# A change to a kernel

A Trainium2 kernel in raw Bass. Each change is traced through the code before it is run; then its result is given, and at the end why.

## The inputs

From the reference program:

~~~python
kernel_name = 'mk_cond_resid_d2_seqx_r2_4dc504'
~~~

The reference program's inputs, by name, type and shape:

~~~text
x: float32 [8, 1024, 512]
itok_B_0_8: int32 [8]
condB_tauraws: float32 [8]
cond_256: float32 [8, 128]
condB_bn2: float32 [8]
cond_1024: float32 [8, 512]
L0_cond_W1: float32 [10, 512, 128]
L0_cond_b1: float32 [10, 128]
L0_cond_W2: float32 [10, 128, 512]
L0_cond_b2: float32 [10, 512]
L0_cond_gamma: float32 [10, 512]
L0_cond_beta: float32 [10, 512]
L1_cond_tau_ctx: float32 []
L1_cond_Wg: float32 [512, 1024]
L1_cond_bg: float32 [512]
L1_cond_Wn1: float32 [128, 512]
L1_cond_bn1: float32 [128]
L1_cond_Wsoma: float32 [512, 512]
L1_cond_bsoma: float32 [512]
L1_cond_Wtemp: float32 [512, 512]
L1_cond_btemp: float32 [512]
L1_cond_Wout: float32 [512, 512]
L1_cond_gamma: float32 [512]
L1_cond_beta: float32 [512]
~~~

## The kernel

This version passes the check below. Parts that the changes do not touch are left out, as marked.

~~~python
import concourse.bass as bass
from concourse import mybir
from contextlib import ExitStack
P = 128
BATCHES, SEQ, C = 8, 1024, 512
A = 128
D = 8
LANGS = 10
TOK = 512
TILES = BATCHES * SEQ // TOK
NB = TOK // P
NC = C // P
L = 32
NI = P // L
NQ = 4
NH = D // NQ
SPANS = TOK // L
LEVELS = 10
EPS = 1e-5
HC = C // 2
PIECES = NB * NH * 2
AT_DBITS = 0
AT_DMASK = AT_DBITS + 5 * L
AT_QBITS = AT_DMASK + L
AT_QMASK = AT_QBITS + 5 * 32
AT_TBITS = AT_QMASK + 32
AT_RBITS = AT_TBITS + 5 * L
AT_IMASK = AT_RBITS + 5
BITS = AT_IMASK + NI
AL_JD, AL_Q, AL_ROW, AL_CTX = 0, 1, 3, 11
ALS = 12
def cond_resid_kernel(nc, x, xc, ids, w1, w2, b1, b2, g0, be0, wg, wn1, wsoma, wtemp, wout, wn2,
                      bg, g1, be1, cols, taus, bn2, blend, eye, bits, out):
    F = mybir.dt.float32
    R = mybir.dt.float32r
    ALU = mybir.AluOpType
    ACT = mybir.ActivationFunctionType
    AX = mybir.AxisListType
    out_tiles = out.rearrange("b (h t) c -> (b h) t c", t=TOK)
    ctx = ExitStack()
    with ctx:
        def sb(name, shape, dt=F):
            return ctx.enter_context(nc.sbuf_tensor(name, shape, dt))
        def bank(name):
            return ctx.enter_context(nc.psum_tensor(name, [P, 512], F))
        def sem(name):
            return ctx.enter_context(nc.semaphore(name))
        Wg = [sb(f"Wg_{p}", [P, 2 * NC, C], R) for p in ("hi", "lo")]
        Wn1 = [sb(f"Wn1_{p}", [P, NC, A], R) for p in ("hi", "lo")]
        Wsoma = [sb(f"Wsoma_{p}", [P, NC, C], R) for p in ("hi", "lo")]
        Wtemp = [sb(f"Wtemp_{p}", [P, NC, C], R) for p in ("hi", "lo")]
        Wout = sb("Wout", [P, NC, C])
# ... lines 53 to 77 left out
        x1 = [sb(f"x1_{n}", [P, NB, C]) for n in range(2)]
        x1T = [sb(f"x1T_{p}", [P, NC, TOK], R) for p in ("hi", "lo")]
        seq = [sb(f"seq_{p}", [P, NC, TOK], R) for p in ("hi", "lo")]
        Arep = sb("Arep", [P, NB * NI, NH, L])
        Bm = sb("Bm", [P, NB, NI, D])
        g = sb("g", [P, 2, C])
        U = sb("U", [P, 4, NI, HC])
# ... lines 85 to 88 left out
        V = [sb(f"V_{n}", [P, C]) for n in range(2)]
        T_sb = [hid, sb("T_sb", [P, C])]
        soma = sb("soma", [P, NC, TOK])
        stats0, stats1 = ([V[n][:, at:at + 6 * NB].rearrange("p (b s) -> p b s", s=6) for n in range(2)]
                          for at in (128, 160))
        mv0 = sb("mv0", [P, NB, 2])
        mv1 = sb("mv1", [P, NB, 2])
        rows4 = sb("rows4", [P, 4, NB])
        rstd0, rstd1, minus_half, ema_last = (rows4[:, n, :] for n in range(4))
        g_dram = nc.dram_tensor("g_spans", [2, L, NI * C], F, kind="Internal").ap()
        x1_dram = nc.dram_tensor("x1_tiles", [2, P, NB * C], F, kind="Internal").ap()
        stage = [soma[:, :, :], res, T_sb[1][:, :].rearrange("p (n m) -> p n m", n=NC)]
        spare = Arep[:, :, :, :].rearrange("p b h t -> p (b h t)")
        con = spare[:, 0:BITS]
# ... lines 103 to 109 left out
        blend_x = ema.rearrange("p n t -> p (n t)")[:, 0:3 * NC * P].rearrange("p (a n c) -> p a n c", a=3, n=NC)
        chan = [bank(f"chan{n}") for n in range(3)]
        tokp = [bank(f"tokp{n}") for n in range(2)]
        Tp = [bank(f"Tp{n}") for n in range(2)]
# ... lines 114 to 122 left out
        x1_stored = sem("x1_stored")
        g_stored = sem("g_stored")
        grep_in = [sem(f"grep_in{n}") for n in range(2)]
        stored = sem("stored")
        names = {"h": 1, "temp": 4, "n1": 1, "soma": 4, "trx": 4, "tt": 4, "out": 4, "y": 4, "wg": 4,
                 "m": 1, "mrep": 1, "S": 2, "Uused": PIECES // 2, "T": 4}
        full = {n: sem(f"{n}_full") for n in names}
        blend_spread = sem("blend_spread")
        split_hi = sem("split_hi")
        h_ready, gate_ready, h1_ready, soma_ready = sem("h_ready"), sem("gate_ready"), sem("h1_ready"), sem("soma_ready")
        msig_ready, sig_ready, x1hi_ready = sem("msig_ready"), sem("sig_ready"), sem("x1hi_ready")
        T_ready, thi_ready, out_copied, emahi_ready = sem("T_ready"), sem("thi_ready"), sem("out_copied"), sem("emahi_ready")
        scaled_ready = sem("scaled_ready")
        setup_exp = sem("setup_exp")
        split_lo = [sem(f"split_lo{n}") for n in range(5)]
        setup_step = sem("setup_step")
        blend_ready = sem("blend_ready")
        tables_ready = sem("tables_ready")
        sg_ready, ln1_step = sem("sg_ready"), sem("ln1_step")
        y_ready, ln0_step, x1_ready = sem("y_ready"), sem("ln0_step"), sem("x1_ready")
        m_pre, m_ready, Bm_ready, mrep_ready, A_ready = sem("m_pre"), sem("m_ready"), sem("Bm_ready"), sem("mrep_ready"), sem("A_ready")
        pre_ready, g_ready, U_ready, V_ready = sem("pre_ready"), sem("g_ready"), sem("U_ready"), sem("V_ready")
        ema_ready, last_kept, emalo_ready = sem("ema_ready"), sem("last_kept"), sem("emalo_ready")
        x1lo_ready, tlo_ready = sem("x1lo_ready"), sem("tlo_ready")
        half_ready = sem("half_ready")
        rstd0_ready, rstd1_ready = sem("rstd0_ready"), sem("rstd1_ready")
        res_ready = sem("res_ready")
        whole_ready, xb2_ready, xbeta_ready, x1b_ready = sem("whole_ready"), sem("xb2_ready"), sem("xbeta_ready"), sem("x1b_ready")
        def upto(per_tile, tile, j):
            return tile * per_tile + (j + 1)
        def run_slots(eng, slot, first=-1):
            pairs = (TILES - 2) // 2
            for k in range(first, 1):
                slot(k, k & 1, False, k >= 0, True, (k - 1) // 2)
            if first < 1:
                with eng.Fori(0, pairs) as r:
                    slot(r * 2 + 1, 1, True, True, True, r)
                    slot(r * 2 + 2, 0, True, True, True, r)
            for k in range(2 * pairs + 1, TILES + 1):
                slot(k, k & 1, True, k < TILES, k + 1 < TILES, (k - 1) // 2)
        chan_order = [("trx", 0, b) for b in range(1, 4)] + [("temp", -1, e) for e in range(4)] \
            + [("soma", 0, e) for e in range(4)] + [("trx", 1, 0)]
        tok_tail = [("n1", 0, 0)] + [("wg", 0, b) for b in range(4)] + [("tt", 0, b) for b in range(4)]
        tok_order = [("h", 1, 0)] + [item for b in range(4) for item in (("out", -1, b), ("y", 1, b))] + tok_tail
        tok_order_first = [("h", 1, 0)] + [("y", 1, b) for b in range(4)] + tok_tail
        read_by = {"h": h_ready, "temp": sg_ready, "n1": h1_ready, "soma": soma_ready, "trx": x1lo_ready,
                   "tt": tlo_ready, "out": out_copied, "y": y_ready, "wg": pre_ready}
        def tok_order_of(k):
            return tok_order_first if isinstance(k, int) and k <= 0 else tok_order
        def bank_of(order, banks, name, j):
            at = [n for n, (s, _, i) in enumerate(order) if (s, i) == (name, j)][0]
            return banks[at % len(banks)]
        def wait_bank(pe, order, banks, k, name, j):
            at = [n for n, (s, _, i) in enumerate(order) if (s, i) == (name, j)][0]
            while True:
                at -= len(banks)
                if at < 0:
                    at += len(order)
                    k = k - 1
                s, ahead, i = order[at]
                tile = k + ahead
                if isinstance(k, int):
                    if k < -1:
                        return
                    if not 0 <= tile < TILES:
                        continue
                pe.wait_ge(read_by[s], upto(names[s], tile, i))
                return
        block = ctx.enter_context(nc.Block())
        @block.sync
        def _(sp):
            def load_language(batch):
                one = sp.value_load(lang[0:1, bass.ds(batch, 1)], min_val=0, max_val=LANGS - 1)
                sp.dma_start(W1[:, :, :], w1[bass.ds(one, 1)].rearrange("a (n p) m -> p (a n) m", p=P)).then_inc(ld_lang, 16)
                sp.dma_start(W2[:, :], w2[bass.ds(one, 1)].rearrange("a p m -> p (a m)")).then_inc(ld_lang, 16)
                sp.dma_start(b1_col[:, :], b1[bass.ds(one, 1)].rearrange("a (p m) -> p (a m)", p=P)).then_inc(ld_lang, 16)
                for row, src in ((b2_row, b2), (gamma0_row, g0), (beta0_row, be0)):
                    sp.dma_start(row[:, :], src[bass.ds(one, 1)].to_broadcast([P, C])).then_inc(ld_lang, 16)
            def load_split(n, src, dst):
                sp.dma_start(dst, src.rearrange("(n p) m -> p n m", p=P)).then_inc(ld_split[n], 16)
            def load_x(tile):
                sp.dma_start(x_t[:, :, :], x[bass.ds(tile, 1)].rearrange("a (n p) c -> p (a n) c", p=P)).then_inc(ld_x, 16)
            def load_xT(tile):
                sp.dma_start(xT[:, :, :], xc[bass.ds(tile, 1)].rearrange("a (n p) t -> p (a n) t", p=P)).then_inc(ld_xT, 16)
# ... lines 207 to 224 left out
            def second_loads():
                sp.wait_ge(full["h"], 1)
                load_xT(1)
                sp.wait_ge(split_lo[1], 1)
                load_split(3, wg[C:2 * C], stage[0])
                sp.wait_ge(x1_ready, NB)
                load_x(1)
                sp.wait_ge(split_lo[2], 1)
                load_split(4, wtemp, stage[1])
                sp.dma_start(Wout[:, :, :], wout.rearrange("(n p) m -> p n m", p=P)).then_inc(ld_wout, 16)
                sp.dma_start(x1_dram[0], x1[0][:, :, :].rearrange("p b c -> p (b c)")).then_inc(x1_stored, 16)
            def slot(k, odd, has_prev, has_cur, has_next, r):
                if not has_prev:
                    second_loads()
                elif has_next:
                    if odd:
                        load_language(r + 1)
                    sp.wait_ge(U_ready, upto(PIECES, k - 1, 3 * PIECES // 4 - 1))
                    load_x(k + 1)
                    sp.wait_ge(U_ready, upto(PIECES, k - 1, PIECES - 1))
                    load_xT(k + 1)
                if has_prev:
                    if has_next:
                        sp.wait_ge(full["h"], upto(1, k + 1, 0))
                    else:
                        sp.wait_ge(U_ready, upto(PIECES, k - 1, PIECES - 1))
                    sp.dma_start(x1_back[:, :, :].rearrange("p b c -> p (b c)"), x1_dram[odd ^ 1]).then_inc(ld_back, 16)
                def store_result():
                    for b in range(NB):
                        sp.wait_ge(res_ready, upto(4, k - 1, b))
                        sp.dma_start(out_tiles[bass.ds(k - 1, 1), b * P:(b + 1) * P, :].rearrange("a p c -> p (a c)"),
                                     res[:, b, :]).then_inc(stored, 16)
                if not has_cur:
                    store_result()
                if has_cur:
                    for b in range(NB):
                        sp.wait_ge(g_ready, upto(4, k, b))
                        sp.dma_start(g_dram[b % 2].rearrange("s (i c) -> i s c", i=NI), g[:, b % 2, :]).then_inc(g_stored, 16)
                        if b == 1 and has_prev:
                            store_result()
                        sp.wait_ge(g_stored, 16 * upto(4, k, b))
                        sp.dma_start(grep[b % 2][:, :, :].rearrange("p i c -> p (i c)"),
                                     g_dram[b % 2].unsqueeze(0).to_broadcast([NQ, L, NI * C])).then_inc(grep_in[b % 2], 16)
                if has_next:
                    sp.wait_ge(x1_stored, 16 * upto(1, k, 0))
                    sp.dma_start(x1_dram[odd ^ 1], x1[odd ^ 1][:, :, :].rearrange("p b c -> p (b c)")).then_inc(x1_stored, 16)
            first_loads()
            run_slots(sp, slot, first=0)
            sp.wait_ge(stored, 16 * NB * TILES)
            sp.wait_ge(x1_stored, 16 * TILES)
        @block.gpsimd
        def _(pool):
            nc.gpsimd.memset(minus_half, -0.5).then_inc(half_ready, 1)
            pool.wait_ge(half_ready, 1)
            def slot(k, odd, has_prev, has_cur, has_next, r):
                if has_cur:
                    for n in range(NC):
                        if n == 0:
                            if has_prev:
                                pool.wait_ge(full["Uused"], upto(PIECES // 2, k - 1, PIECES // 2 - 1))
                            pool.wait_ge(x1lo_ready, upto(4, k, NB - 1))
                        if n == 0 and not has_prev:
                            pool.wait_ge(blend_spread, 1)
                        nc.gpsimd.tensor_tensor(ema[:, n, :], x1T[0][:, n, :].bitcast(F), x1T[1][:, n, :].bitcast(F),
                                                ALU.add).then_inc(whole_ready, 1)
                if has_next:
                    pool.wait_ge(ld_x, 16 * upto(1, k + 1, 0))
                    if odd:
                        pool.wait_ge(ld_lang, 96 * (r + 2))
                    for b in range(NB):
                        if has_prev:
                            pool.wait_ge(g_ready, upto(4, k - 1, b))
                            if b == 0:
                                pool.wait_ge(x1_stored, 16 * upto(1, k - 1, 0))
                        nc.gpsimd.tensor_tensor(x1[odd ^ 1][:, b, :], x_t[:, b, :], b2_row[:, :], ALU.add).then_inc(xb2_ready, 1)
                    for b in range(NB):
                        pool.wait_ge(xb2_ready, upto(4, k + 1, b))
                        nc.gpsimd.tensor_tensor(x_t[:, b, :], x_t[:, b, :], beta0_row[:, :], ALU.add).then_inc(xbeta_ready, 1)
                if has_prev:
                    pool.wait_ge(ld_back, 16 * upto(1, k - 1, 0))
                    if isinstance(k, int):
                        pool.wait_ge(ld_rows, 16 * 4)
                    for b in range(NB):
                        nc.gpsimd.tensor_tensor(x1_back[:, b, :], x1_back[:, b, :], beta1_row[:, :], ALU.add).then_inc(x1b_ready, 1)
                    pool.wait_ge(ln1_step, upto(13, k - 1, 8))
                    nc.gpsimd.tensor_tensor(rstd1, rstd1, minus_half, ALU.pow).then_inc(rstd1_ready, 1)
                if has_next:
                    pool.wait_ge(ln0_step, upto(13, k + 1, 8))
                    nc.gpsimd.tensor_tensor(rstd0, rstd0, minus_half, ALU.pow).then_inc(rstd0_ready, 1)
                    if not has_cur:
                        pool.wait_ge(split_hi, 2)
                        nc.gpsimd.tensor_tensor(Wsoma[1][:, :, :], stage[0], Wsoma[0][:, :, :].bitcast(F),
                                                ALU.subtract).then_inc(split_lo[1], 1)
                if has_prev:
                    for b in range(NB):
                        pool.wait_ge(scaled_ready, upto(4, k - 1, b))
                        pool.wait_ge(x1b_ready, upto(4, k - 1, b))
                        nc.gpsimd.tensor_tensor(res[:, b, :], res[:, b, :], x1_back[:, b, :], ALU.add).then_inc(res_ready, 1)
            run_slots(pool, slot)
        @block.scalar
        def _(act):
            def split(n, stage_n, dst):
                act.wait_ge(ld_split[n], 16)
                nc.scalar.activation(dst, stage[stage_n], ACT.Identity).then_inc(split_hi, 1)
            def slot(k, odd, has_prev, has_cur, has_next, r):
                def high(name, tile, b, ps, dst, ready):
                    act.wait_ge(full[name], upto(4, tile, b))
                    nc.scalar.activation(dst[0][:, :, b * P:(b + 1) * P],
                                         ps[:, :].rearrange("p (n t) -> p n t", n=NC),
                                         ACT.Identity).then_inc(ready, 1)
                def soma_gelu(e):
                    act.wait_ge(full["soma"], upto(4, k, e))
                    nc.scalar.activation(soma[:, e, :], bank_of(chan_order, chan, "soma", e)[:, :], ACT.Gelu,
                                         bias=col[:, 1 + e:2 + e]).then_inc(soma_ready, 1)
                def x1_high(tile, b):
                    high("trx", tile, b, bank_of(chan_order, chan, "trx", b), x1T, x1hi_ready)
                def trace_high(b):
                    high("tt", k, b, bank_of(tok_order, tokp, "tt", b), seq, thi_ready)
                if has_cur:
                    for b in range(1, NB):
                        x1_high(k, b)
                for e in range(NC):
                    if has_prev:
                        ps = bank_of(chan_order, chan, "temp", e)
                        act.wait_ge(full["temp"], upto(4, k - 1, e))
                        nc.scalar.activation(ps[:, :], ps[:, :], ACT.Sigmoid, bias=col[:, 5 + e:6 + e]).then_inc(gate_ready, 1)
                if has_next:
                    act.wait_ge(full["h"], upto(1, k + 1, 0))
                    nc.scalar.activation(hid[:, :], bank_of(tok_order_of(k), tokp, "h", 0)[:, :], ACT.Relu,
                                         bias=b1_col[:, :]).then_inc(h_ready, 1)
                if has_cur:
                    for n in range(NC):
                        act.wait_ge(ema_ready, upto(4, k, n))
                        nc.scalar.activation(seq[0][:, n, :], ema[:, n, :], ACT.Identity).then_inc(emahi_ready, 1)
                if has_prev:
                    for b in range(NB):
                        act.wait_ge(full["out"], upto(4, k - 1, b))
                        nc.scalar.activation(res[:, b, :], bank_of(tok_order_of(k), tokp, "out", b)[:, :],
                                             ACT.Identity).then_inc(out_copied, 1)
                if has_cur:
                    if not has_prev:
                        split(3, 0, Wg[0][:, NC:2 * NC, :])
                    act.wait_ge(full["n1"], upto(1, k, 0))
                    nc.scalar.activation(hid[:, :], bank_of(tok_order_of(k), tokp, "n1", 0)[:, :], ACT.Gelu,
                                         bias=col[:, 0:1]).then_inc(h1_ready, 1)
                    if not has_prev:
                        act.wait_ge(split_lo[3], 1)
                    soma_gelu(0)
                    act.wait_ge(m_pre, upto(1, k, 0))
                    nc.scalar.activation(m_nat, m_nat, ACT.Sigmoid).then_inc(msig_ready, 1)
                if has_prev:
                    act.wait_ge(rstd1_ready, upto(1, k - 1, 0))
                    for b in range(NB):
                        act.wait_ge(ln1_step, upto(13, k - 1, 9 + b))
                        nc.scalar.activation(res[:, b, :], res[:, b, :], ACT.Identity, scale=rstd1[:, b:b + 1]).then_inc(scaled_ready, 1)
                def open_gate(b):
                    act.wait_ge(pre_ready, upto(4, k, b))
                    nc.scalar.activation(g[:, b % 2, :], g[:, b % 2, :], ACT.Sigmoid).then_inc(sig_ready, 1)
                def trace(b):
                    act.wait_ge(full["T"], upto(4, k, b))
                    nc.scalar.activation(T_sb[b % 2][:, :], Tp[b % 2][:, :], ACT.Identity).then_inc(T_ready, 1)
                if has_cur:
                    for b in range(3):
                        open_gate(b)
                        if b == 0 and not has_prev:
                            split(4, 1, Wtemp[0][:, :, :])
                    trace(0)
                    open_gate(3)
                    soma_gelu(1)
                    trace(1)
                    soma_gelu(2)
                    trace_high(0)
                    trace(2)
                    trace_high(1)
                    soma_gelu(3)
                    trace(3)
                    trace_high(2)
                if has_next:
                    if not has_cur:
                        split(0, 2, Wn1[0][:, :, :])
                        split(1, 0, Wsoma[0][:, :, :])
                        split(2, 1, Wg[0][:, 0:NC, :])
                    x1_high(k + 1, 0)
                if has_cur:
                    trace_high(3)
            act.wait_ge(ld_small, 96)
            nc.scalar.activation(alpha[:, 0, :], alpha[:, 0, :], ACT.Exp).then_inc(setup_exp, 1)
            act.wait_ge(blend_ready, 1)
            nc.scalar.activation(blend_c, blend_c, ACT.Exp).then_inc(setup_exp, 1)
            act.wait_ge(blend_spread, 1)
            for hh in range(NH):
                nc.scalar.activation(w_qs[:, hh, :], Tp[hh][:, :], ACT.Identity)
            nc.scalar.activation(w_jd[:, :], smp[:, :], ACT.Identity).then_inc(setup_exp, 1)
            run_slots(act, slot)
        @block.vector
        def _(dve):
            steps = [0]
            def link(ins):
                steps[0] += 1
                ins.then_inc(setup_step, 1)
                dve.wait_ge(setup_step, steps[0])
            V_ = nc.vector
            def split(n, stage_n, dst):
                dve.wait_ge(split_hi, n + 1)
                V_.tensor_tensor(dst[1], stage[stage_n], dst[0].bitcast(F), ALU.subtract).then_inc(split_lo[n], 1)
            def small_tables():
                dve.wait_ge(ld_small, 96)
                link(V_.tensor_reduce(blend_s, blend_c, AX.X, ALU.max))
                V_.tensor_tensor(blend_c, blend_c, blend_s.unsqueeze(2).to_broadcast([P, NC, D]), ALU.subtract).then_inc(blend_ready, 1)
                dve.wait_ge(setup_exp, 1)
                link(V_.tensor_scalar(alpha[:, 0, :], alpha[:, 0, :], 1.0, None, ALU.add))
                link(V_.reciprocal(alpha[:, 0, :], alpha[:, 0, :]))
                V_.tensor_copy(alpha_ctx[:, :], alpha[:, 0, AL_CTX:AL_CTX + 1])
                dve.wait_ge(setup_exp, 2)
                link(V_.tensor_reduce(blend_s, blend_c, AX.X, ALU.add))
                link(V_.reciprocal(blend_s, blend_s))
                link(V_.tensor_tensor(blend_c, blend_c, blend_s.unsqueeze(2).to_broadcast([P, NC, D]), ALU.mult))
                for hh in range(NH):
                    for n in range(NC):
                        V_.tensor_copy(blend_x[:, hh, n, :].rearrange("p (q s) -> p q s", q=NQ),
                                       blend_c[:, n, hh * NQ:(hh + 1) * NQ].unsqueeze(2).to_broadcast([P, NQ, L]))
                for n in range(NC):
                    last = V_.tensor_copy(blend_x[:, 2, n, :].rearrange("p (j d) -> p j d", d=D),
                                          blend_c[:, n, :].unsqueeze(1).to_broadcast([P, SPANS, D]))
                last.then_inc(blend_ready, 1)
            def decay_tables():
                def bits_at(at, width):
                    return con[:, at:at + 5 * width].rearrange("p (n t) -> p n t", n=5)
                for n in range(1, LEVELS):
                    link(V_.tensor_tensor(alpha[:, n, :], alpha[:, n - 1, :], alpha[:, n - 1, :], ALU.mult))
                link(V_.tensor_scalar(alpha_1, alpha, 1.0, None, ALU.subtract))
                V_.tensor_tensor(factors[:, :, 0, :], bits_at(AT_TBITS, L),
                                 alpha_1[:, 0:5, AL_JD].unsqueeze(2).to_broadcast([P, 5, L]), ALU.mult)
                V_.tensor_tensor(factors[:, :, 1:3, :], bits_at(AT_DBITS, L).unsqueeze(2).to_broadcast([P, 5, NH, L]),
                                 alpha_1[:, 0:5, AL_Q:AL_Q + NH].unsqueeze(3).to_broadcast([P, 5, NH, L]), ALU.mult)
                V_.tensor_tensor(factors[:, :, 3, :], bits_at(AT_QBITS, 32),
                                 alpha_1[:, 5:10, AL_JD].unsqueeze(2).to_broadcast([P, 5, 32]), ALU.mult)
                link(V_.tensor_tensor(factors_s, alpha_1[:, 0:5, AL_ROW:AL_ROW + D],
                                      con[:, AT_RBITS:AT_RBITS + 5].unsqueeze(2).to_broadcast([P, 5, D]), ALU.mult))
                power, power_s = factors[:, 0, :, :], factors_s[:, 0, :]
                V_.tensor_scalar(power, power, 1.0, None, ALU.add)
                link(V_.tensor_scalar(power_s, power_s, 1.0, None, ALU.add))
                for n in range(1, 5):
                    V_.scalar_tensor_tensor(power, factors[:, n, :, :], 1.0, power, ALU.add, ALU.mult)
                    link(V_.scalar_tensor_tensor(power_s, factors_s[:, n, :], 1.0, power_s, ALU.add, ALU.mult))
                V_.tensor_tensor(Dpow[:, :, :], power[:, 1:3, :],
                                 con[:, AT_DMASK:AT_DMASK + L].unsqueeze(1).to_broadcast([P, NH, L]), ALU.mult)
                V_.tensor_tensor(Qpow, power[:, 3, :], con[:, AT_QMASK:AT_QMASK + 32], ALU.mult)
                link(V_.tensor_scalar(Tpow, power[:, 0, :], alpha[:, 0, AL_JD:AL_JD + 1], None, ALU.mult))
                V_.tensor_tensor(Epow[:, :, :].rearrange("p x (i t) -> p (x i) t", t=L), Qpow.unsqueeze(2).to_broadcast([P, 32, L]),
                                 Tpow.unsqueeze(1).to_broadcast([P, 32, L]), ALU.mult)
                V_.tensor_tensor(Rpow[:, :, :], power_s.unsqueeze(1).to_broadcast([P, NI, D]),
                                 con[:, AT_IMASK:AT_IMASK + NI].unsqueeze(2).to_broadcast([P, NI, D]),
                                 ALU.mult).then_inc(tables_ready, 1)
                dve.wait_ge(tables_ready, 1)
            def slot(k, odd, has_prev, has_cur, has_next, r):
                new = x1[odd ^ 1]
                def low(tile, b, ps, dst, hi_ready, ready):
                    dve.wait_ge(hi_ready, upto(4, tile, b))
                    at = slice(b * P, (b + 1) * P)
                    V_.tensor_tensor(dst[1][:, :, at], ps[:, :].rearrange("p (n t) -> p n t", n=NC),
                                     dst[0][:, :, at].bitcast(F), ALU.subtract).then_inc(ready, 1)
                def context(n):
                    if odd and n == 0:
                        dve.wait_ge(last_kept, upto(1, k - 1, 0))
                    dve.wait_ge(whole_ready, upto(4, k, n))
                    V_.tensor_tensor_scan(ema[:, n, :], alpha_ctx[:, 0:1].to_broadcast([P, TOK]), ema[:, n, :],
                                          ema_last[:, n:n + 1] if odd else 0.0, ALU.mult, ALU.add).then_inc(ema_ready, 1)
                def x1_low(tile, b):
                    low(tile, b, bank_of(chan_order, chan, "trx", b), x1T, x1hi_ready, x1lo_ready)
                def trace_low(b):
                    low(k, b, bank_of(tok_order, tokp, "tt", b), seq, thi_ready, tlo_ready)
                if has_cur:
                    for b in range(1, NB):
                        x1_low(k, b)
                if has_cur and not has_prev:
                    split(0, 2, [w[:, :, :] for w in Wn1])
                    split(2, 1, [w[:, 0:NC, :] for w in Wg])
                for e in range(NC):
                    if has_prev:
                        dve.wait_ge(gate_ready, upto(4, k - 1, e))
                        V_.tensor_tensor(soma[:, e, :], bank_of(chan_order, chan, "temp", e)[:, :], soma[:, e, :],
                                         ALU.mult).then_inc(sg_ready, 1)
                    if has_cur and e:
                        context(e - 1)
                if has_cur:
                    context(NC - 1)
                    for n in range(NC):
# ... lines 513 to 515 left out
                def input_statistics(b):
                    dve.wait_ge(y_ready, upto(4, k + 1, b))
                    V_.bn_stats(stats0[odd][:, b, :], new[:, b, :]).then_inc(ln0_step, 1)
                for b in range(NB):
# ... lines 520 to 522 left out
                    if has_next:
                        dve.wait_ge(full["y"], upto(4, k + 1, b))
                        dve.wait_ge(xb2_ready, upto(4, k + 1, b))
                        V_.tensor_tensor(new[:, b, :], bank_of(tok_order_of(k), tokp, "y", b)[:, :], new[:, b, :],
                                         ALU.add).then_inc(y_ready, 1)
                        if b:
# ... lines 529 to 531 left out
                if has_next:
                    input_statistics(NB - 1)
                if has_cur and not has_prev:
                    split(3, 0, [w[:, NC:2 * NC, :] for w in Wg])
                if has_prev:
# ... lines 537 to 547 left out
                if has_next:
# ... lines 549 to 553 left out
                    V_.tensor_scalar(rstd0, mv0[:, :, 1], EPS, None, ALU.add).then_inc(ln0_step, 1)
                if has_cur:
                    dve.wait_ge(full["m"], upto(1, k, 0))
                    V_.tensor_tensor(m_nat, smp[:, 0:NB * D].rearrange("p (b d) -> p b d", b=NB),
                                     bn2_row[:, :].unsqueeze(1).to_broadcast([P, NB, D]), ALU.add).then_inc(m_pre, 1)
# ... lines 559 to 562 left out
                def input_normed():
                    dve.wait_ge(rstd0_ready, upto(1, k + 1, 0))
                    for b in range(NB):
                        dve.wait_ge(ln0_step, upto(13, k + 1, 9 + b))
                        dve.wait_ge(xbeta_ready, upto(4, k + 1, b))
                        V_.scalar_tensor_tensor(new[:, b, :], new[:, b, :], rstd0[:, b:b + 1], x_t[:, b, :],
                                                ALU.mult, ALU.add).then_inc(x1_ready, 1)
                if has_cur:
                    dve.wait_ge(msig_ready, upto(1, k, 0))
                    V_.tensor_scalar(m_nat, m_nat, 0.5, None, ALU.add).then_inc(m_ready, 1)
                if has_next:
                    input_normed()
                if has_cur:
                    dve.wait_ge(m_ready, upto(1, k, 0))
                    V_.tensor_tensor(Bm[:, :, :, :], m_nat.unsqueeze(2).to_broadcast([P, NB, NI, D]),
                                     Rpow[:, :, :].unsqueeze(1).to_broadcast([P, NB, NI, D]), ALU.mult).then_inc(Bm_ready, 1)
                    def products(b, hh):
                        for c in range(2):
                            n = 4 * b + 2 * hh + c
                            if b == 0 and hh == 0 and c == 0:
                                dve.wait_ge(A_ready, upto(1, k, 0))
                            if hh == 0 and c == 0:
                                dve.wait_ge(grep_in[b % 2], 16 * upto(2, k, b // 2))
                            if c == 0 and b == 0:
                                if has_prev and hh == 1:
                                    dve.wait_ge(stored, 16 * upto(4, k - 1, NB - 1))
                            elif c == 0:
                                dve.wait_ge(full["Uused"], upto(PIECES // 2, k, n // 2 - 2))
                            at = slice(c * HC, (c + 1) * HC)
                            V_.tensor_tensor(U[:, (n + 2) % 4, :, :], grep[b % 2][:, :, at],
                                             w_qs[:, hh, at].unsqueeze(1).to_broadcast([P, NI, HC]), ALU.mult).then_inc(U_ready, 1)
                    def gate_logits(b):
                        dve.wait_ge(full["wg"], upto(4, k, b))
                        if b == 2:
                            dve.wait_ge(full["S"], upto(2, k, 0))
                        V_.tensor_tensor(g[:, b % 2, :], bank_of(tok_order_of(k), tokp, "wg", b)[:, :], bg_row[:, :],
                                         ALU.add).then_inc(pre_ready, 1)
                    def gated(b):
                        dve.wait_ge(sig_ready, upto(4, k, b))
                        V_.tensor_tensor(g[:, b % 2, :], g[:, b % 2, :], x1[odd][:, b, :], ALU.mult).then_inc(g_ready, 1)
                    def span_states(half):
                        rows = slice(half * 64, half * 64 + 64)
                        dve.wait_ge(full["S"], upto(2, k, half))
                        V_.tensor_tensor(V[odd][rows, :], smp[rows, :], w_jd[rows, :], ALU.mult).then_inc(V_ready, 1)
                    if not has_prev:
                        dve.wait_ge(ld_rows, 16 * 4)
                    gate_logits(0)
                    dve.wait_ge(full["mrep"], upto(1, k, 0))
                    V_.tensor_copy(m_rep.rearrange("p (b i) h -> p b i h", b=NB),
                                   smp[:, 32:32 + NI * NB * NH].rearrange("p (i b h) -> p b i h", i=NI, b=NB)).then_inc(mrep_ready, 1)
                    gated(0)
                    if not has_prev:
                        split(4, 1, [w[:, :, :] for w in Wtemp])
                        dve.wait_ge(setup_exp, 3)
                    dve.wait_ge(mrep_ready, upto(1, k, 0))
                    V_.tensor_tensor(Arep[:, :, :, :],
                                     m_rep.unsqueeze(3).to_broadcast([P, NB * NI, NH, L]),
                                     Dpow[:, :, :].unsqueeze(1).to_broadcast([P, NB * NI, NH, L]),
                                     ALU.mult).then_inc(A_ready, 1)
                    gate_logits(1)
                    gated(1)
                    products(0, 0)
                    span_states(0)
                    gate_logits(2)
                    products(0, 1)
                    gated(2)
                    products(1, 0)
                    products(1, 1)
                    gate_logits(3)
                    gated(3)
                    products(2, 0)
                    span_states(1)
                    products(2, 1)
                    trace_low(0)
                    products(3, 0)
                    trace_low(1)
                    products(3, 1)
                    trace_low(2)
                if has_next:
                    x1_low(k + 1, 0)
                if has_cur:
                    trace_low(3)
            small_tables()
            decay_tables()
            run_slots(dve, slot)
        @block.tensor
        def _(pe):
            def product(dst, lhsT, rhs, steps, signal):
                for n in range(steps):
                    last = nc.tensor.matmul(dst, lhsT(n), rhs(n), start=(n == 0), stop=(n == steps - 1))
                last.then_inc(full[signal], 1)
            def split_product(dst, lhsT, rhs, steps, first=True, final=True):
                for n in range(steps):
                    for m, (a, b) in enumerate(((0, 0), (0, 1), (1, 0))):
                        last = nc.tensor.matmul(dst, lhsT(a, n), rhs(b, n), start=(first and n == 0 and m == 0),
                                                stop=(final and n == steps - 1 and m == 2))
                return last
            def slot(k, odd, has_prev, has_cur, has_next, r):
                def chan_bank(name, j):
                    wait_bank(pe, chan_order, chan, k, name, j)
                    return bank_of(chan_order, chan, name, j)
                def tok_bank(name, j):
                    wait_bank(pe, tok_order_of(k), tokp, k, name, j)
                    return bank_of(tok_order_of(k), tokp, name, j)
                def x1_by_channels(tile, new, b):
                    ps = chan_bank("trx", b)
                    pe.wait_ge(x1_ready, upto(4, tile, b))
                    for n in range(NC):
                        last = nc.tensor.transpose(ps[:, n * P:(n + 1) * P], new[:, b, n * P:(n + 1) * P], ident[:, :])
                    last.then_inc(full["trx"], 1)
                def temporal_gate(e):
                    ps = chan_bank("temp", e)
                    if e == 0:
                        pe.wait_ge(tlo_ready, upto(4, k - 1, NB - 1))
                        if isinstance(k, int):
                            pe.wait_ge(split_lo[4], 1)
                    at = slice(e * P, (e + 1) * P)
                    split_product(ps[:, :], lambda a, n: Wtemp[a][:, n, at], lambda a, n: seq[a][:, n, :],
                                  NC).then_inc(full["temp"], 1)
                def soma_of(e):
                    ps = chan_bank("soma", e)
                    at = slice(e * P, (e + 1) * P)
                    split_product(ps[:, :], lambda a, n: Wsoma[a][:, n, at], lambda a, n: x1T[a][:, n, :],
                                  NC).then_inc(full["soma"], 1)
                if has_cur:
                    for b in range(1, NB):
                        x1_by_channels(k, x1[odd], b)
                for e in range(NC):
                    if has_prev:
                        temporal_gate(e)
                if has_next:
                    pe.wait_ge(ld_xT, 16 * upto(1, k + 1, 0))
                    if odd:
                        pe.wait_ge(ld_lang, 96 * (r + 2))
                    ps = tok_bank("h", 0)
                    product(ps[:, :], lambda n: W1[:, n, :], lambda n: xT[:, n, :], NC, "h")
                for b in range(NB):
                    if has_prev:
                        if b == 0:
                            pe.wait_ge(sg_ready, upto(4, k - 1, NC - 1))
                            if isinstance(k, int):
                                pe.wait_ge(ld_wout, 16)
                        ps = tok_bank("out", b)
                        product(ps[:, :], lambda n: soma[:, n, b * P:(b + 1) * P], lambda n: Wout[:, n, :], NC, "out")
                    if has_next:
                        if b == 0:
                            pe.wait_ge(h_ready, upto(1, k + 1, 0))
                        ps = tok_bank("y", b)
                        product(ps[:, :], lambda n: hid[:, b * P:(b + 1) * P], lambda n: W2[:, :], 1, "y")
                if has_cur:
                    ps = tok_bank("n1", 0)
                    pe.wait_ge(x1lo_ready, upto(4, k, NB - 1))
                    if not has_prev:
                        pe.wait_ge(split_lo[0], 1)
                    split_product(ps[:, :], lambda a, n: Wn1[a][:, n, :], lambda a, n: x1T[a][:, n, :], NC).then_inc(full["n1"], 1)
                    if not has_prev:
                        pe.wait_ge(split_lo[1], 1)
                    soma_of(0)
                    pe.wait_ge(h1_ready, upto(1, k, 0))
                    if has_prev:
                        pe.wait_ge(V_ready, upto(2, k - 1, 1))
                    else:
                        pe.wait_ge(setup_exp, 3)
                        pe.wait_ge(ld_rows, 16 * 4)
                    for b in range(NB):
                        last = nc.tensor.matmul(smp[:, b * D:(b + 1) * D], hid[:, b * P:(b + 1) * P], Wn2[:, :],
                                                start=True, stop=True)
                    last.then_inc(full["m"], 1)
                    if not has_prev:
                        pe.wait_ge(split_lo[2], 1)
                        pe.wait_ge(split_lo[3], 1)
                    pe.wait_ge(emalo_ready, upto(4, k, NC - 1))
                def value_gate(b, part):
                    ps = tok_bank("wg", b) if part == 0 else bank_of(tok_order_of(k), tokp, "wg", b)
                    src, at = (x1T, seq)[part], slice(b * P, (b + 1) * P)
                    last = split_product(ps[:, :], lambda a, n: src[a][:, n, at], lambda a, n: Wg[a][:, part * NC + n, :],
                                         NC, first=part == 0, final=part == 1)
                    if part:
                        last.then_inc(full["wg"], 1)
                def spread_modulation():
                    pe.wait_ge(m_ready, upto(1, k, 0))
                    for i in range(NI):
                        for q in range(NQ):
                            last = nc.tensor.matmul(smp[q * L:(q + 1) * L, 32 + 8 * i:40 + 8 * i], ident[:, i * L:(i + 1) * L],
                                                    U[:, 3, NI - 1, q:NB * D:NQ], start=True, stop=True)
                    last.then_inc(full["mrep"], 1)
                def span_states(half):
                    pe.wait_ge(g_ready, upto(4, k, 2 * half + 1))
                    if half == 0:
                        pe.wait_ge(Bm_ready, upto(1, k, 0))
                        pe.wait_ge(mrep_ready, upto(1, k, 0))
                    for b in (2 * half, 2 * half + 1):
                        last = nc.tensor.matmul(smp[b * 32:(b + 1) * 32, :], Bm[:, b, :, :].rearrange("p i d -> p (i d)"),
                                                g[:, b % 2, :], start=True, stop=True)
                    last.then_inc(full["S"], 1)
                def within_spans(b, hh):
                    if b == 0 and hh == 0:
                        pe.wait_ge(A_ready, upto(1, k, 0))
                    if hh == 0:
                        if b >= 2 or has_prev:
                            pe.wait_ge(T_ready, upto(4, k, b - 2))
                        elif b == 0:
                            pe.wait_ge(setup_exp, 3)
                    for c in range(2):
                        n = 4 * b + 2 * hh + c
                        pe.wait_ge(U_ready, upto(PIECES, k, n))
                        at = slice(c * HC, (c + 1) * HC)
                        for i in range(NI):
                            last = nc.tensor.matmul(Tp[b % 2][i * L:(i + 1) * L, at], Arep[:, b * NI + i, hh, :],
                                                    U[:, (n + 2) % 4, i, :], start=(hh == 0 and c == 0), stop=False)
                    last.then_inc(full["Uused"], 1)
                def from_before(b):
                    if b == 0 and not has_prev:
                        pe.wait_ge(tables_ready, 1)
                    pe.wait_ge(V_ready, upto(2, k, b // 2))
                    rows = slice(0, 64 * (b // 2 + 1))
                    if odd:
                        nc.tensor.matmul(Tp[b % 2][:, :], Epow[:, NB + b, :], V[0][:, :], start=False, stop=False)
                    nc.tensor.matmul(Tp[b % 2][:, :], Epow[rows, b, :], V[odd][rows, :],
                                     start=False, stop=True).then_inc(full["T"], 1)
                def trace_by_channels(b):
                    ps = tok_bank("tt", b)
                    pe.wait_ge(T_ready, upto(4, k, b))
                    for n in range(NC):
                        last = nc.tensor.transpose(ps[:, n * P:(n + 1) * P], T_sb[b % 2][:, n * P:(n + 1) * P], ident[:, :])
                    last.then_inc(full["tt"], 1)
                if has_cur:
                    value_gate(0, 0)
                    value_gate(0, 1)
                    spread_modulation()
                    value_gate(1, 0)
                    value_gate(1, 1)
                    value_gate(2, 0)
                    span_states(0)
                    value_gate(2, 1)
                    within_spans(0, 0)
                    value_gate(3, 0)
                    within_spans(0, 1)
                    from_before(0)
                    value_gate(3, 1)
                    within_spans(1, 0)
                    soma_of(1)
                    within_spans(1, 1)
                    from_before(1)
                    span_states(1)
                    soma_of(2)
                    within_spans(2, 0)
                    trace_by_channels(0)
                    within_spans(2, 1)
                    from_before(2)
                    trace_by_channels(1)
                    within_spans(3, 0)
                    soma_of(3)
                    within_spans(3, 1)
                    from_before(3)
                    trace_by_channels(2)
                if has_next:
                    x1_by_channels(k + 1, x1[odd ^ 1], 0)
                if has_cur:
                    trace_by_channels(3)
            pe.wait_ge(ld_small, 96)
            pe.wait_ge(blend_ready, 2)
            for n in range(NC):
                at = slice(n * P, (n + 1) * P)
                for hh in range(NH):
                    nc.tensor.transpose(Tp[hh][:, at], blend_x[:, hh, n, :], ident[:, :])
                last = nc.tensor.transpose(smp[:, at], blend_x[:, 2, n, :], ident[:, :])
            last.then_inc(blend_spread, 1)
            run_slots(pe, slot)
def shape_constants():
    import numpy as np
    r = np.arange(P)
    con = np.zeros((P, BITS), np.float32)
    t = np.arange(32)
    def bits(at, n):
        n = np.clip(n, 0, 31)
        for k in range(5):
            con[:, at + 32 * k:at + 32 * (k + 1)] = (n >> k) & 1
    d = t[None, :] - (r % L)[:, None]
    bits(AT_DBITS, d)
    con[:, AT_DMASK:AT_DMASK + L] = d >= 0
    n = t[None, :] - (r // D)[:, None] - 1
    bits(AT_QBITS, n)
    con[:, AT_QMASK:AT_QMASK + 32] = n >= 0
    bits(AT_TBITS, np.broadcast_to(t[None, :], (P, 32)))
    for k in range(5):
        con[:, AT_RBITS + k] = ((L - 1 - r % L) >> k) & 1
    con[:, AT_IMASK:AT_IMASK + NI] = (r // L)[:, None] == np.arange(NI)[None, :]
    return con
def kernel(x, itok_B_0_8, condB_tauraws, cond_256, condB_bn2, cond_1024, L0_cond_W1, L0_cond_b1, L0_cond_W2,
           L0_cond_b2, L0_cond_gamma, L0_cond_beta, L1_cond_tau_ctx, L1_cond_Wg, L1_cond_bg, L1_cond_Wn1,
           L1_cond_bn1, L1_cond_Wsoma, L1_cond_bsoma, L1_cond_Wtemp, L1_cond_btemp, L1_cond_Wout,
           L1_cond_gamma, L1_cond_beta):
    import numpy as np
    import concourse.bacc as bacc
    from concourse.bass_utils import run_bass_kernel_spmd
    c = np.ascontiguousarray
    x = np.asarray(x)
    xs = x.reshape(TILES, TOK, C)
    taus = np.asarray(condB_tauraws)
    rows = np.arange(P)
    tau_table = np.concatenate([taus[rows % D][:, None], taus[rows // L][:, None], taus[NQ + rows // L][:, None],
                                np.broadcast_to(taus[None, :], (P, D)),
                                np.broadcast_to(np.asarray(L1_cond_tau_ctx).reshape(1, 1), (P, 1))], axis=1)
    by_chunk = lambda v: np.asarray(v).reshape(NC, P).T
    cols = np.concatenate([np.asarray(L1_cond_bn1)[:, None], by_chunk(L1_cond_bsoma), by_chunk(L1_cond_btemp)], axis=1)
    arrays = {
# ... lines 870 to 881 left out
    args = {n: nc.dram_tensor(f"in_{n}", a.shape, mybir.dt.from_np(a.dtype), kind="ExternalInput").ap()
            for n, a in arrays.items()}
    out = nc.dram_tensor("out", (BATCHES, SEQ, C), mybir.dt.float32, kind="ExternalOutput").ap()
# ... lines 885 to 888 left out
~~~

## The check

Each version is built for the chip and then run in the instruction-level simulator with its race detector on. The run must end, and the outputs must be finite and agree with the reference within bounds. A version can fail by a data race, a semaphore race, a deadlock, NaN or inf, wrong values, a read of memory that it has not written, or a refusal by the build. The simulator fills memory that was never written with NaN and refuses most reads of bytes that still belong to an earlier tile.

## Change 1, to the kernel above

~~~diff
--- before.py
+++ after.py
@@ -161,7 +161,7 @@
             for k in range(2 * pairs + 1, TILES + 1):
                 slot(k, k & 1, True, k < TILES, k + 1 < TILES, (k - 1) // 2)
         chan_order = [("trx", 0, b) for b in range(1, 4)] + [("temp", -1, e) for e in range(4)] \
-            + [("soma", 0, e) for e in range(4)] + [("trx", 1, 0)]
+            + [("soma", 0, e) for e in range(3)] + [("trx", 1, 0), ("soma", 0, 3)]
         tok_tail = [("n1", 0, 0)] + [("wg", 0, b) for b in range(4)] + [("tt", 0, b) for b in range(4)]
         tok_order = [("h", 1, 0)] + [item for b in range(4) for item in (("out", -1, b), ("y", 1, b))] + tok_tail
         tok_order_first = [("h", 1, 0)] + [("y", 1, b) for b in range(4)] + tok_tail
@@ -396,7 +396,6 @@
                     trace_high(0)
                     trace(2)
                     trace_high(1)
-                    soma_gelu(3)
                     trace(3)
                     trace_high(2)
                 if has_next:
@@ -407,6 +406,7 @@
                     x1_high(k + 1, 0)
                 if has_cur:
                     trace_high(3)
+                    soma_gelu(3)
             act.wait_ge(ld_small, 96)
             nc.scalar.activation(alpha[:, 0, :], alpha[:, 0, :], ACT.Exp).then_inc(setup_exp, 1)
             act.wait_ge(blend_ready, 1)
@@ -679,11 +679,14 @@
                     at = slice(e * P, (e + 1) * P)
                     split_product(ps[:, :], lambda a, n: Wtemp[a][:, n, at], lambda a, n: seq[a][:, n, :],
                                   NC).then_inc(full["temp"], 1)
-                def soma_of(e):
-                    ps = chan_bank("soma", e)
+                def soma_of(e, chunks=(0, NC)):
+                    ps = chan_bank("soma", e) if chunks[0] == 0 else bank_of(chan_order, chan, "soma", e)
                     at = slice(e * P, (e + 1) * P)
-                    split_product(ps[:, :], lambda a, n: Wsoma[a][:, n, at], lambda a, n: x1T[a][:, n, :],
-                                  NC).then_inc(full["soma"], 1)
+                    last = split_product(ps[:, :], lambda a, n: Wsoma[a][:, chunks[0] + n, at],
+                                         lambda a, n: x1T[a][:, chunks[0] + n, :], chunks[1] - chunks[0],
+                                         first=chunks[0] == 0, final=chunks[1] == NC)
+                    if chunks[1] == NC:
+                        last.then_inc(full["soma"], 1)
                 if has_cur:
                     for b in range(1, NB):
                         x1_by_channels(k, x1[odd], b)
@@ -812,7 +815,7 @@
                     from_before(2)
                     trace_by_channels(1)
                     within_spans(3, 0)
-                    soma_of(3)
+                    soma_of(3, (0, NC // 2))
                     within_spans(3, 1)
                     from_before(3)
                     trace_by_channels(2)
@@ -820,6 +823,7 @@
                     x1_by_channels(k + 1, x1[odd ^ 1], 0)
                 if has_cur:
                     trace_by_channels(3)
+                    soma_of(3, (NC // 2, NC))
             pe.wait_ge(ld_small, 96)
             pe.wait_ge(blend_ready, 2)
             for n in range(NC):
~~~

### Trace

1. The hunks in diff order.
 - `chan_order`: the last two entries become `("soma", 0, e)` for e 0..2, `("trx", 1, 0)`, `("soma", 0, 3)`. This moves trx 0 and soma 3 among the three `chan` PSUM banks and changes every `wait_bank` that looks back at them.
 - ACT: `soma_gelu(3)` leaves its place before `trace(3)`.
 - ACT: `soma_gelu(3)` returns as the last action of the slot, after `x1_high(k + 1, 0)` and `trace_high(3)`.
 - PE: `soma_of` takes `chunks`. It calls `chan_bank` only for the first part, passes `first`/`final`, and increments `full["soma"]` only in the last part.
 - PE: after `within_spans(3, 0)` only chunks 0..1 of soma 3 are issued.
 - PE: chunks 2..3 of soma 3 are issued after `x1_by_channels(k + 1, ...)` and `trace_by_channels(3)`.

2. Banks under the new order. The positions are trx1 0, trx2 1, trx3 2, temp0..3 3..6, soma0..2 7..9, trx0 10, soma3 11. Twelve entries over three banks put trx0 in chan1 and soma3 in chan2. Does each reuse wait for the right reader?
 - soma3 (11) looks back to 8, soma1: `soma_ready` >= 4k+2.
 - trx0 (10) looks back to 7, soma0: `soma_ready` >= 4k+1.
 - Next slot trx1 (0) looks back to 9, soma2 of k-1: 4(k-1)+3.
 - trx2 (1) looks back to 10, trx0 with tile k: `x1lo_ready` >= 4k+1.
 - trx3 (2) looks back to 11, soma3 of k-1: `soma_ready` >= 4(k-1)+4.
 At k=-1, trx0 meets soma tile -1, temp tile -2 and trx tile -1, all skipped, and then `if k < -1: return`. At k=0, trx2 waits for `x1lo_ready` >= 1, from slot -1. ACT still issues gelu 0, 1, 2, 3 in order, so the counts identify the gelus. The banks are guarded.

3. Is the split accumulation in chan2 sound? Part one has `first=True`, so start falls on n=0, m=0. Part two has `first=False`, so it has no start. Between them PE writes `Tp`, trx0 in chan1, and the tt transposes in `tokp`. None of these is chan2, so no start clears its bits. Per the Trainium skill's PSUM page, a matmul without the first flag adds where the bit is set. The chunk indices `chunks[0] + n` give 0,1 and then 2,3, and stop is set at the end only. The sum is complete.

4. Can the new order deadlock? In slot 0 PE runs trx0 of tile 1, needing soma0's gelu and `x1_ready`; both come earlier on ACT and DVE. Then comes `trace_by_channels(3)`, whose bank looks back to tt1 (`tlo_ready` >= 2), and it needs `T_ready` >= 4. ACT does `trace(3)`, `trace_high(2)`, `x1_high(1, 0)`, `trace_high(3)`, then waits on `full["soma"]` >= 4. PE reaches the second part without waiting for anything that follows that gelu. DVE waits for `x1hi_ready` and `thi_ready`, both from before it. There is no cycle. At the last slot with has_cur (k=15) the next-tile parts vanish and the chain is shorter.

5. Is `soma[:, 3, :]` ready for the next slot's gating? DVE multiplies it after `gate_ready` for e=3, which ACT raises later than `soma_gelu(3)`. The PSUM page calls the ScalarE queue strict FIFO, and the gate itself follows three `x1_high` activations. The old reader, the "out" matmul of tile k-1, is behind `out_copied` on ACT itself. The gate increment stands behind the gelu in that queue, so this move raises nothing printed against it.

6. Now the moving operand of part two: `x1T[a][:, chunks[0] + n, :]`, chunks 2 and 3, all 512 tokens, for a=0 and a=1. Who next writes those bytes? ACT's `x1_high(k + 1, 0)` writes `dst[0][:, :, b * P:(b + 1) * P]`, that is `x1T[0][:, 0:4, 0:128]`. Its only wait is `act.wait_ge(full["trx"], upto(4, k + 1, 0))`, at k=0 a value of 5.
 In the earlier version PE issued all of soma 3 before the transposes that raise `full["trx"]`. The TensorE page says matmuls complete in program order, so that count also proved that soma 3 had finished reading. In the changed version the increment comes from `x1_by_channels(k + 1, x1[odd ^ 1], 0)`, which PE issues before `soma_of(3, (NC // 2, NC))`. The count therefore says nothing about part two.

7. Does anything else order that write against that read? From PE's side, between the trx transposes and part two stand `tlo_ready` >= 4k+2 and `T_ready` >= 4k+4. They come from DVE `trace_low(1)` and ACT `trace(3)`, both earlier in their queues than `x1_high(k + 1, 0)` and `x1_low(k + 1, 0)`. Part two takes no `chan_bank` wait, since `chunks[0]` is 2. From ACT's side, `trace_high(3)` waits for tt3, but it comes after `x1_high` and is still ahead of part two. So the pair is unordered in both directions.

8. The same holds for DVE. `x1_low(k + 1, 0)` writes `x1T[1][:, :, 0:128]` after `x1hi_ready` only, and part two reads `x1T[1]` through the b=1 operand of the `(0, 1)` pairing. This is a second unordered pair on the low half.

9. When is it met first? Slot -1 has no current tile. Slot 0 has both has_cur and has_next, so tile 1's token block 0 is written over tile 0's chunks 2..3 while soma 3 of tile 0 still has to read them. ACT is ready as soon as `trx` reaches 5, while PE has four transposes to issue before part two, so the accesses fall close together or in the wrong order. It recurs in each slot up to k=14.

10. Weighing: banks, accumulation flags and progress hold. The certain fault is the missing order on `x1T` between PE's late reads and the ACT and DVE writes for the next tile. Where the write lands first, the soma channels 384..511 for tokens 0..127 of the tile mix two tiles, so wrong values may follow. The detector should report the unordered accesses first, in slot 0. The forecast is a data race in SBUF.

Verdict before the run: it fails with a data race (chance of passing: 3 in 100).

### Result

The version failed with a data race.

~~~text
RaceCondition: Single-core race (core 0)
WRITE(x1T_hi) without proper synchronization with prior op READ(x1T_hi) which is PE instruction #309, but this WRITE is only synchronized with PE instructions through #302.
Prior Instruction I-2349 :  PE Matmult out=[dt.float32@chan2_set:[[512, 128], [1, 512]]] in=[dt.float32r@x1T_hi_set+1024:[[2048, 128], [1, 512]], dt.float32r@Wsoma_lo_set+1408:[[2048, 128], [1, 128]]] start_tensor_calc=False stop_tensor_calc=False tile_size=(128, 128) tile_position=(0, 0) 
Current Instruction I-725 : ACT Activation wait:S[trx_full]>=5 out=[dt.float32r@x1T_hi_set:[[2048, 128], [512, 4], [1, 128]]] in=[dt.float32@chan1_set:[[512, 128], [1, 512]], 0, 1, 0] func=ActivationFunctionType.Identity  update:S[x1hi_ready]++1
~~~

## Trying a fix

Steps 6 to 8 found this: PE #309 is a part-two matmul reading `x1T_hi` at +1024, chunk 2, while the activation waits only on `trx_full` >= 5, covering PE through #302. The repair must make ACT wait for soma 3's finish; DVE then inherits it through `x1hi_ready`.

~~~diff
--- before.py
+++ after.py
@@ -404,4 +404,6 @@
                         split(1, 0, Wsoma[0][:, :, :])
                         split(2, 1, Wg[0][:, 0:NC, :])
+                    if has_cur:
+                        act.wait_ge(full["soma"], upto(4, k, NC - 1))
                     x1_high(k + 1, 0)
                 if has_cur:
~~~

The count 4k+4 comes from the last matmul of part two, so the ACT write follows every `x1T` read, and `x1_low` follows ACT. The new risk is a cycle: before part two PE needs only `soma_ready` from gelu 0, `x1_ready`, `T_ready` 4k+4 and `tlo_ready` 4k+2, all raised earlier in the ACT and DVE queues. Slot -1 skips the wait. Banks and sums stay as traced, so a pass is likely. Chance of passing: 93 in 100.

The patched version passed the check.

The run confirms that the added wait closes the race without a deadlock; a chip was not tried. The patch cures the fault and keeps the split. It gives up the overlap of `x1_high(k + 1, 0)` with part two, and holds `trace_high(3)` back too. Issuing part two before `x1_by_channels` would also serve. "PE needs only" holds from those transposes on: earlier, `within_spans(3, 1)` also waits for `U_ready`.

## Why change 1 failed

The TensorE page of the Trainium skill has matmuls complete in program order, so a count vouches for PE work issued up to its increment and for nothing issued later. Before the change, the whole of `soma_of(3)` stood ahead of `x1_by_channels(k + 1, ...)`, so the wait on `full["trx"]` covered its reads.

A chip would be exposed too: the skill's overview says that the engines are independent and that unsynchronized access to the same memory is a real hazard.

The trace in hindsight. The forecast was right. Step 6 decided it, and step 7 ruled out any other ordering.

One false detail: step 5, "the gate itself follows three x1_high activations". In slot 16 `has_cur` is false, so no `x1_high` precedes the gates; the queue order still puts `soma_gelu(3)` of tile 15 first.

Step 8's pair on the low half is not named in the message; it follows from the code. In the patched version `x1_low(k + 1, 0)` still waits for `x1hi_ready`, which ACT now raises only after soma 3 is complete. The mixed values of step 10 were not seen in any run.

To carry over. When part of a matmul group is moved behind another PE instruction whose semaphore increment lets an engine overwrite that group's operand, check whether the increment still follows the last read of that operand, or whether another wait orders the overwrite after that read.
